# A change to a kernel

A Trainium2 kernel in Tile. Each change is traced through the code before it is run; then its result is given, and at the end why.

## The inputs

From the reference program:

~~~python
kernel_name = 'mk_adaln_d1_jaxref_r4_555c22'
~~~

The reference program's inputs, by name, type and shape:

~~~text
L0_attn_x: float32 [4, 512, 512]
L0_attn_Wq: float32 [512, 2048]
L0_attn_bq: float32 [2048]
L0_attn_Wk: float32 [512, 2048]
L0_attn_bk: float32 [2048]
L0_attn_Wv: float32 [512, 2048]
L0_attn_bv: float32 [2048]
L0_attn_Wo: float32 [2048, 512]
L0_attn_bo: float32 [512]
L0_ffn_gate_weight: float32 [8, 512]
L0_ffn_w_gate: float32 [8, 352, 512]
L0_ffn_w_up: float32 [8, 352, 512]
L0_ffn_w_down: float32 [8, 512, 352]
L0_ffn_sw_gate: float32 [704, 512]
L0_ffn_sw_up: float32 [704, 512]
L0_ffn_sw_down: float32 [512, 704]
L0_c: float32 [4, 512]
L0_wmod: float32 [512, 3072]
~~~

## The kernel

This version passes the check below. Parts that the changes do not touch are left out, as marked.

~~~python
from contextlib import ExitStack
import concourse.bass as bass
import concourse.tile as tile
from concourse import mybir
from concourse._compat import with_exitstack
from concourse.masks import make_causal_mask, make_identity
F32 = mybir.dt.float32
AF = mybir.ActivationFunctionType
ALU = mybir.AluOpType
AX = mybir.AxisListType
PSUM = bass.MemoryType.PSUM
P = 128
B, S, D = 4, 512, 512
H, DH = 16, 128
NE, F, NSH = 8, 352, 2
NC = D // P
NTB = S // P
GH = 2
NG = H // GH
QT = S // H
FCH = [(0, 128), (128, 128), (256, 96)]
FS = NSH * F
SCH = [(i * P, min(P, FS - i * P)) for i in range(-(-FS // P))]
EW = 2 * NC * F + len(FCH) * D
SW = 2 * NC * FS + len(SCH) * D
EGU = 2 * NC * F
TOPK = 2
CAP = B * S
NT = TOPK * B * S // P + NE - 1
NFILL = 5
NROW = NE * CAP + (NE - 1) * P
I32 = mybir.dt.int32
MASKED = -3.0e38
EPS = 1e-5
SA, CA, GA, SB, CB, GB = range(6)
@with_exitstack
def adaln_block_kernel(
    ctx: ExitStack,
    tc: tile.TileContext,
    x: bass.AP,
    wq: bass.AP,
    wk: bass.AP,
    wv: bass.AP,
    wo: bass.AP,
    bq: bass.AP,
    bk: bass.AP,
    bv: bass.AP,
    bo: bass.AP,
    cond: bass.AP,
    wmod: bass.AP,
    router: bass.AP,
    wexp: bass.AP,
    wshr: bass.AP,
    out: bass.AP,
):
    nc = tc.nc
    qscale = DH**-0.5
# ... lines 58 to 63 stand in the diff
    make_identity(nc, ident)
    cmask = const.tile([P, P], F32, name="cmask")
    make_causal_mask(nc, cmask, mask_val=MASKED)
    ones = const.tile([P, P], F32, name="ones")
    nc.gpsimd.memset(ones, 1.0)
    before = const.tile([P, P], F32, name="before")
    nc.gpsimd.affine_select(
        out=before,
        in_=ones,
        compare_op=ALU.is_gt,
        fill=0.0,
        base=0,
        pattern=[[1, P]],
        channel_multiplier=-1,
    )
    rank = const.tile([P, NE], F32, name="rank")
    slot0 = const.tile([P, NE], F32, name="slot0")
    full = const.tile([P, B * NTB], F32, name="full")
    ltri = const.tile([P, NE, NE], F32, name="ltri")
    tileno = const.tile([P, NT], F32, name="tileno")
    nc.gpsimd.memset(ltri, 0.0)
    for e in range(NE):
        nc.gpsimd.memset(rank[:, e : e + 1], float(NE - e))
        nc.gpsimd.memset(slot0[:, e : e + 1], float(CAP * e))
        nc.gpsimd.memset(ltri[:, e, : e + 1], 1.0)
    for k in range(B * NTB):
        nc.gpsimd.memset(full[:, k : k + 1], float(k * P))
    for i in range(NT):
        nc.gpsimd.memset(tileno[:, i : i + 1], float(i))
    nothing = const.tile([P, P], F32, name="nothing")
    nc.gpsimd.memset(nothing, 0.0)
    dram = ctx.enter_context(tc.tile_pool(name="dram", bufs=1, space=bass.MemoryType.DRAM))
    xs = dram.tile([NROW, D], F32, name="xs")
    ys = dram.tile([NT * P, D], F32, name="ys")
    cT = const.tile([P, NC, B], F32, name="cT")
    nc.sync.dma_start(out=cT, in_=cond)
    xres = const.tile([P, B * NTB, D], F32, name="xres")
    hT = const.tile([P, NC, B * S], F32, name="hT")
# ... lines 102 to 110 stand in the diff
    at = const.tile([P, B * NTB, NE], F32, name="at")
    seen = const.tile([P, B * NTB + 1, NE], F32, name="seen")
    nc.gpsimd.memset(seen[:, 0, :], 0.0)
    def load_x(b):
        nc.sync.dma_start(
# ... lines 116 to 174 stand in the diff
            nc.vector.bn_stats(st, xres[:, b * NTB + t, :])
            nc.vector.bn_aggr(mv[:, t, :], st)
        rstd = small.tile([P, NTB], F32, tag="rstd", name=f"rstd_{n}_{b}")
        nc.vector.tensor_scalar_add(rstd, mv[:, :, 1], EPS)
        nc.vector.reciprocal(rstd, rstd)
        nc.scalar.activation(rstd, rstd, AF.Sqrt)
        xh = work.tile([P, NTB, D], F32, tag="xh", bufs=1, name=f"xh_{n}_{b}")
        for t in range(NTB):
            nc.vector.tensor_scalar(
                xh[:, t, :],
                xres[:, b * NTB + t, :],
                mv[:, t, 0:1],
                rstd[:, t : t + 1],
# ... lines 188 to 200 stand in the diff
                nc.tensor.transpose(
                    pt[:, t * P : (t + 1) * P], xh[:, t, c * P : (c + 1) * P], ident
                )
            dst = hT[:, c, b * S : (b + 1) * S]
            if n == 2:
                nc.scalar.copy(dst, pt)
            else:
# ... lines 208 to 219 stand in the diff
        def t8(tag):
            return small.tile([P, NTB, NE], F32, tag=tag, bufs=2, name=f"{tag}_{b}")
        def t1(tag):
            return small.tile([P, NTB], F32, tag=tag, bufs=2, name=f"{tag}_{b}")
        pl = bank("pt", f"prt_{b}")[:, : NTB * NE].rearrange("p (t e) -> p t e", e=NE)
        for t in range(NTB):
            for c in range(NC):
                nc.tensor.matmul(
                    pl[:, t, :],
                    lhsT=hT[:, c, b * S + t * P : b * S + (t + 1) * P],
                    rhs=gwT[:, c, :],
                    start=(c == 0),
                    stop=(c == NC - 1),
                )
        sc, red = t8("sc"), t1("red")
        nc.vector.tensor_copy(sc, pl)
        nc.vector.tensor_reduce(red, sc, AX.X, ALU.max)
        nc.vector.tensor_tensor(sc, sc, bc(red), ALU.subtract)
        nc.scalar.activation(sc, sc, AF.Exp)
        nc.vector.tensor_reduce(red, sc, AX.X, ALU.add)
        nc.vector.reciprocal(red, red)
        nc.vector.tensor_tensor(sc, sc, bc(red), ALU.mult)
        blks = slice(b * NTB, (b + 1) * NTB)
        def top(k):
            best, first = t1(f"m{k}"), t1(f"f{k}")
            hot = hots[k][:, blks, :]
            nc.vector.tensor_reduce(best, sc, AX.X, ALU.max)
            nc.vector.tensor_tensor(hot, sc, bc(best), ALU.is_equal)
            nc.vector.tensor_tensor(
                hot, hot, rank.unsqueeze(1).to_broadcast([P, NTB, NE]), ALU.mult
            )
            nc.vector.tensor_reduce(first, hot, AX.X, ALU.max)
            nc.vector.tensor_tensor(hot, hot, bc(first), ALU.is_equal)
            return best, hot
        m1, hot1 = top(0)
        nc.vector.scalar_tensor_tensor(
# ... lines 256 to 261 stand in the diff
            k = b * NTB + t
            nc.vector.tensor_add(seen[:, k + 1, :], seen[:, k, :], hit[:, t, :])
        pr = bank("pt", f"prk_{b}")[:, : NTB * NE]
        nc.tensor.matmul(
            pr, lhsT=before, rhs=hit.rearrange("p t e -> p (t e)"), start=True, stop=False
        )
        nc.tensor.matmul(
            pr,
            lhsT=ones,
            rhs=seen[:, blks, :].rearrange("p t e -> p (t e)"),
            start=False,
            stop=True,
        )
        nc.vector.tensor_tensor(
            at[:, blks, :],
            pr.rearrange("p (t e) -> p t e", e=NE),
            slot0.unsqueeze(1).to_broadcast([P, NTB, NE]),
            ALU.add,
        )
        for k, hot in ((0, hot1), (1, hot2)):
            mine, slot = t8("mine"), t1("slot")
            nc.vector.tensor_mul(mine, hot, at[:, blks, :])
            nc.vector.tensor_reduce(slot, mine, AX.X, ALU.add)
            nc.vector.tensor_copy(slots[k][:, blks], slot)
            for t in range(NTB):
                sent = nc.gpsimd.indirect_dma_start(
                    out=xs,
                    out_offset=bass.IndirectOffsetOnAxis(
                        ap=slots[k][:, b * NTB + t : b * NTB + t + 1], axis=0
                    ),
                    in_=xh[:, t, :],
                    in_offset=None,
# ... lines 294 to 305 stand in the diff
        def over(a, n):
            return a.unsqueeze(1).to_broadcast([P, n, a.shape[1]])
        def each(a, n):
            return a.unsqueeze(2).to_broadcast([P, a.shape[1], n])
        pn = bank("pt", "pn")[:, :NE]
        nc.tensor.matmul(pn, lhsT=ones, rhs=seen[:, B * NTB, :], start=True, stop=True)
        count = t("count", NE)
        nc.vector.tensor_copy(count, pn)
        begun = t("begun", NE, B * NTB)
        nc.vector.tensor_tensor(
            begun, each(count, B * NTB), over(full, NE), ALU.is_gt
        )
        tiles = t("tiles", NE)
        nc.vector.tensor_reduce(tiles, begun, AX.X, ALU.add)
        upto = t("upto", NE, NE)
        nc.vector.tensor_tensor(upto, ltri, over(tiles, NE), ALU.mult)
        ends = t("ends", NE)
        nc.vector.tensor_reduce(ends, upto, AX.X, ALU.add)
        past = t("past", NT, NE)
        nc.vector.tensor_tensor(past, each(tileno, NE), over(ends, NT), ALU.is_ge)
        which = t("which", NT)
        nc.vector.tensor_reduce(which, past, AX.X, ALU.add)
        nc.vector.tensor_scalar_min(which, which, float(NE - 1))
        expert_of = t("expert_of", NT, dt=I32)
        nc.vector.tensor_copy(expert_of, which)
        step = t("step", NE)
        nc.vector.tensor_scalar(
            step, tiles, float(-P), float(CAP), op0=ALU.mult, op1=ALU.add
        )
        nc.vector.tensor_tensor(past, past, over(step, NT), ALU.mult)
        nc.vector.tensor_reduce(which, past, AX.X, ALU.add)
        nc.vector.scalar_tensor_tensor(
            which, tileno, float(P), which, op0=ALU.mult, op1=ALU.add
        )
        row_of = t("row_of", NT, dt=I32)
        nc.vector.tensor_copy(row_of, which)
        move = t("move", NE)
        nc.vector.tensor_sub(move, ends, tiles)
        nc.vector.scalar_tensor_tensor(
            move, move, float(P), slot0, op0=ALU.mult, op1=ALU.subtract
        )
        nc.vector.tensor_add(at, at, over(move, B * NTB))
        rows = []
        for k in range(TOPK):
            mine, row, found = t("mine", B * NTB, NE), t("row", B * NTB), t(f"rows{k}", B * NTB, dt=I32)
            nc.vector.tensor_mul(mine, hots[k], at)
            nc.vector.tensor_reduce(row, mine, AX.X, ALU.add)
            nc.vector.tensor_copy(found, row)
            rows.append(found)
        return expert_of, row_of, rows
    wqp = right.enter_context(tc.tile_pool(name="wq", bufs=1, side="right"))
    wq_sb = wqp.tile([P, NC, H * DH], F32, name="wq_sb")
    att = left.enter_context(tc.tile_pool(name="att", bufs=2))
    ga_bc = att.tile([P, B, D], F32, tag="ga_bc", bufs=1, name="ga_bc")
    def load_group(g):
        cols = slice(g * GH * DH, (g + 1) * GH * DH)
        wk_g = att.tile([P, NC, GH * DH], F32, tag="wk_g", name=f"wk_{g}")
        wv_g = att.tile([P, NC, GH * DH], F32, tag="wv_g", name=f"wv_{g}")
        wo_g = att.tile([P, GH, D], F32, tag="wo_g", name=f"wo_{g}")
        nc.sync.dma_start(out=wk_g, in_=wk[:, cols].rearrange("(c p) n -> p c n", p=P))
        nc.sync.dma_start(out=wv_g, in_=wv[:, cols].rearrange("(c p) n -> p c n", p=P))
        nc.sync.dma_start(out=wo_g, in_=wo[cols, :].rearrange("(h p) n -> p h n", p=P))
        return wk_g, wv_g, wo_g
    def project_q(g):
        qT = att.tile([P, B, GH * QT, H], F32, tag="qT", bufs=1, name=f"qT_{g}")
        for j in range(H):
            pq = bank("pj", f"pq_{g}_{j}")[:, : B * GH * QT]
            for c in range(NC):
                rows = hT[:, c, :].rearrange("p (b s) -> p b s", b=B)
                nc.tensor.matmul(
                    pq,
                    lhsT=wq_sb[:, c, j * DH : (j + 1) * DH],
                    rhs=rows[:, :, g * GH * QT : (g + 1) * GH * QT],
                    start=(c == 0),
                    stop=(c == NC - 1),
                )
            nc.vector.tensor_scalar(
                qT.rearrange("p b t j -> p (b t) j")[:, :, j],
                pq,
                bqT[:, j : j + 1],
                qscale,
                op0=ALU.add,
                op1=ALU.mult,
            )
        return qT.rearrange("p b t j -> p b (t j)")
    def project_v(g, b, wv_g):
        v = att.tile([P, NTB, GH * DH], F32, tag="v", name=f"v_{g}_{b}")
        for s2 in range(NTB // 2):
            pv = bank("pj", f"pv_{g}_{b}_{s2}")
            for s in range(2):
                for c in range(NC):
                    t0 = b * S + (2 * s2 + s) * P
                    nc.tensor.matmul(
                        pv[:, s * 256 : (s + 1) * 256],
# ... lines 400 to 402 left out
                        stop=(c == NC - 1),
                    )
            nc.scalar.copy(
                v[:, 2 * s2 : 2 * s2 + 2, :].rearrange("p s d -> p (s d)"), pv
            )
        return v
    QO = [i * (i + 1) // 2 * P for i in range(NTB)]
    KO = [0, 512, 896, 1152]
    def scores(g, b, hl, qT, wk_g):
        h = g * GH + hl
        pk = bank("pj", f"pk_{h}_{b}")
        for c in range(NC):
            nc.tensor.matmul(
                pk,
                lhsT=wk_g[:, c, hl * DH : (hl + 1) * DH],
                rhs=hT[:, c, b * S : (b + 1) * S],
                start=(c == 0),
                stop=(c == NC - 1),
            )
        kT = att.tile([P, S], F32, tag="kT", name=f"kT_{h}_{b}")
        nc.scalar.activation(kT, pk, AF.Identity, bias=bkT[:, h : h + 1])
        prob = att.tile([P, 10 * P], F32, tag="prob", name=f"prob_{h}_{b}")
        rsum = small.tile([P, NTB], F32, tag="rsum", name=f"rsum_{h}_{b}")
        for i in range(NTB):
            n = (i + 1) * P
            ps = bank("ps", f"ps_{h}_{b}_{i}")
            q0 = hl * S + i * P
            nc.tensor.matmul(
                ps[:, :n],
                lhsT=qT[:, b, q0 : q0 + P],
                rhs=kT[:, :n],
                start=True,
                stop=True,
            )
            nc.vector.tensor_add(ps[:, n - P : n], ps[:, n - P : n], cmask)
            nmax = small.tile([P, 1], F32, tag="nmax", name=f"nmax_{h}_{b}_{i}")
            nc.vector.tensor_reduce(nmax, ps[:, :n], AX.X, ALU.max, negate=True)
            nc.scalar.activation(
                prob[:, QO[i] : QO[i] + n],
                ps[:, :n],
                AF.Exp,
                bias=nmax,
                accum_out=rsum[:, i : i + 1],
            )
        nc.vector.reciprocal(rsum, rsum)
        for i in range(NTB):
            blk = prob[:, QO[i] : QO[i] + (i + 1) * P]
            nc.vector.tensor_scalar_mul(blk, blk, rsum[:, i : i + 1])
        return prob
    def attend(g, b, hl, prob, v):
        h = g * GH + hl
        probT = att.tile([P, 10 * P], F32, tag="probT", name=f"probT_{h}_{b}")
        for js in ((0,), (1,), (2, 3)):
            pt = bank("pt", f"ppt_{h}_{b}_{js[0]}")
            at = 0
            for j in js:
                for i in range(j, NTB):
                    nc.tensor.transpose(
                        pt[:, at : at + P],
                        prob[:, QO[i] + j * P : QO[i] + (j + 1) * P],
                        ident,
                    )
                    at += P
            dst = probT[:, KO[js[0]] : KO[js[0]] + at]
            if js[0] == 0:
                nc.vector.tensor_copy(dst, pt[:, :at])
            else:
                nc.scalar.copy(dst, pt[:, :at])
        po = bank("po", f"po_{h}_{b}")
        for j in range(NTB):
            nc.tensor.matmul(
                po[:, j * P :],
                lhsT=v[:, j, hl * DH : (hl + 1) * DH],
                rhs=probT[:, KO[j] : KO[j] + (NTB - j) * P],
                start=(j == 0),
                stop=(j == NTB - 1),
            )
        oT = att.tile([P, S], F32, tag="oT", bufs=3, name=f"oT_{h}_{b}")
        nc.scalar.activation(oT, po, AF.Identity, bias=bvT[:, h : h + 1])
        return oT
# ... lines 483 to 498 stand in the diff
            nc.vector.tensor_mul(gy, py, ga_bc[:, b, :])
            xt = xres[:, b * NTB + t, :]
            nc.gpsimd.tensor_add(xt, xt, gy)
# ... lines 502 to 510 stand in the diff
        if hl == GH - 1:
            project_out(g, b, state.pop("oT"), wo_g)
    pending = None
    norm_next = None
    shp = None
    for g in range(NG):
        wk_g, wv_g, wo_g = group
        if g + 1 < NG:
            group = load_group(g + 1)
        if 1 <= g <= NFILL:
            n = NROW // P // NFILL
            nc.sync.dma_start(
                out=xs[(g - 1) * n * P : g * n * P, :].rearrange(
                    "(p n) (c w) -> p (n c) w", p=P, w=P
                ),
                in_=nothing.unsqueeze(1).to_broadcast([P, n * NC, P]),
            )
        qT = project_q(g)
        if g == NG - 1:
            right.close()
            shp = right.enter_context(
                tc.tile_pool(name="shared", bufs=1, side="right")
            )
            ws = shp.tile([P, 2 * NC * FS], F32, name="ws")
            nc.sync.dma_start(out=ws, in_=wshr[:, : 2 * NC * FS])
        for b in range(B):
            v = project_v(g, b, wv_g)
            for hl in range(GH):
                prob = scores(g, b, hl, qT, wk_g)
                if pending is not None:
# ... lines 541 to 558 stand in the diff
        pu = bank("ps", f"pup_{b}_{k}")
        for w, ps in enumerate((pg, pu)):
            for c in range(NC):
                nc.tensor.matmul(
                    ps[:fn, :],
                    lhsT=sgu[:, w, c, f0 : f0 + fn],
                    rhs=hT[:, c, b * S : (b + 1) * S],
# ... lines 566 to 572 stand in the diff
        return hid
    sums = {}
    def shared_down(b, k, hid):
        fn = SCH[k][1]
        for t in range(NTB):
            if k == 0:
                sums[t] = bank("po" if t % 2 else "pt", f"pd_{b}_{t}")
            nc.tensor.matmul(
                sums[t],
                lhsT=hid[:fn, t * P : (t + 1) * P],
                rhs=sdn[:fn, k, :],
                start=(k == 0),
                stop=(k == len(SCH) - 1),
# ... lines 586 to 594 stand in the diff
    def other(i):
        if i < 2:
            return {}
        return dict(
            cond=expert[i] != expert[i - 2]
        )
    def load_in(i):
        expert[i] = e = nc.sync.value_load(
            expert_of[0:1, i : i + 1], min_val=0, max_val=NE - 1
        )
        nc.sync.dma_start(
            out=wgu[i % 2],
# ... lines 607 to 612 stand in the diff
        return xt
    def load_down(i):
        e = expert[i]
        nc.sync.dma_start(
            out=wdn[i % 2],
            in_=wexp[bass.ds(e, 1), :, EGU:].rearrange("o p w -> p (o w)"),
            **other(i),
        )
    def tile_in(i, xt):
        pt = bank("pt", f"pxt_{i}")
        for c in range(NC):
            nc.tensor.transpose(
                pt[:, c * P : (c + 1) * P], xt[:, c * P : (c + 1) * P], ident
            )
        xT = moe.tile([P, NC, P], F32, tag="xT", name=f"xT_{i}")
        nc.vector.tensor_copy(xT.rearrange("p c s -> p (c s)"), pt)
        return xT
    def tile_hidden(i, xT):
        pg = bank("pj", f"pgt_{i}")
        pu = bank("ps", f"put_{i}")
        for k, ps in enumerate((pg, pu)):
            for c in range(NC):
                at = (k * NC + c) * F
                nc.tensor.matmul(
                    ps[:, :F],
                    lhsT=xT[:, c, :],
                    rhs=wgu[i % 2][:, at : at + F],
                    start=(c == 0),
                    stop=(c == NC - 1),
                )
        sg = moe.tile([P, F], F32, tag="tsg", name=f"tsg_{i}")
        nc.scalar.activation(sg, pg[:, :F], AF.Silu)
        ht = moe.tile([P, F], F32, tag="ht", name=f"ht_{i}")
        nc.vector.tensor_mul(ht, sg, pu[:, :F])
        return ht
    def tile_turn(i, ht):
        pt = bank("pt", f"pht_{i}")
        for k, (f0, fn) in enumerate(FCH):
            nc.tensor.transpose(pt[:fn, k * P : (k + 1) * P], ht[:, f0 : f0 + fn], ident)
        hT_t = moe.tile([P, len(FCH), P], F32, tag="hTt", name=f"hTt_{i}")
        nc.vector.tensor_copy(
            hT_t[:, 0:2, :].rearrange("p k s -> p (k s)"), pt[:, : 2 * P]
        )
        nc.scalar.copy(hT_t[:96, 2, :], pt[:96, 2 * P : 3 * P])
        return hT_t
    def tile_down(i, hT_t):
        py = bank("po", f"pyt_{i}")
        for k, (_, fn) in enumerate(FCH):
            nc.tensor.matmul(
                py,
                lhsT=hT_t[:fn, k, :],
                rhs=wdn[i % 2][:fn, k * D : (k + 1) * D],
                start=(k == 0),
                stop=(k == len(FCH) - 1),
            )
        yt = moe.tile([P, D], F32, tag="yt", bufs=3, name=f"yt_{i}")
        nc.scalar.copy(yt, py)
# ... lines 670 to 729 stand in the diff
    import numpy as np
    import concourse.bacc as bacc
    from concourse.bass_utils import run_bass_kernel_spmd
    a = {k.removeprefix("L0_"): np.asarray(v) for k, v in inputs.items()}
    def per_head(v):
        return v.reshape(H, DH).T
    def by_chunk(w):
        e, k, n = w.shape
        c = -(-k // P)
        full = np.zeros((e, c * P, n), w.dtype)
        full[:, :k] = w
        return full.reshape(e, c, P, n).transpose(0, 2, 1, 3).reshape(e, P, c * n)
    def chunked(w):
        return w.T.reshape(NC, P, w.shape[0]).transpose(1, 0, 2)
    given = {
        "x": a["attn_x"],
        "wq": a["attn_Wq"],
        "wk": a["attn_Wk"],
        "wv": a["attn_Wv"],
        "wo": a["attn_Wo"],
        "bq": per_head(a["attn_bq"]),
        "bk": per_head(a["attn_bk"]),
        "bv": per_head(a["attn_bv"]),
        "bo": a["attn_bo"].reshape(1, D),
        "cond": chunked(a["c"]),
        "wmod": a["wmod"],
        "router": chunked(a["ffn_gate_weight"]),
        "wexp": np.concatenate(
            [
                by_chunk(a["ffn_w_gate"].transpose(0, 2, 1)),
                by_chunk(a["ffn_w_up"].transpose(0, 2, 1)),
                by_chunk(a["ffn_w_down"].transpose(0, 2, 1)),
            ],
            axis=2,
        ),
        "wshr": np.concatenate(
            [
                by_chunk(a["ffn_sw_gate"].T[None]),
                by_chunk(a["ffn_sw_up"].T[None]),
                by_chunk(a["ffn_sw_down"].T[None]),
            ],
            axis=2,
        )[0],
    }
    nc = bacc.Bacc("TRN2", target_bir_lowering=False, num_devices=1)
    arrays, args = {}, []
    for name, v in given.items():
        v = np.ascontiguousarray(v)
        arrays[f"in_{name}_dram"] = v
        args.append(
            nc.dram_tensor(
                f"in_{name}_dram", v.shape, mybir.dt.from_np(v.dtype), kind="ExternalInput"
            ).ap()
        )
    args.append(nc.dram_tensor("out_0_dram", (B, S, D), F32, kind="ExternalOutput").ap())
    with tile.TileContext(nc) as tc:
        adaln_block_kernel(tc, *args)
    r = run_bass_kernel_spmd(nc, [arrays], core_ids=[0])
    return r.results[0]["out_0_dram"]
~~~

## The check

Each version is built for the chip and then run in the instruction-level simulator with its race detector on. The run must end, and the outputs must be finite and agree with the reference within bounds. A version can fail by a data race, a semaphore race, a deadlock, NaN or inf, wrong values, a read of memory that it has not written, or a refusal by the build. The simulator fills memory that was never written with NaN and refuses most reads of bytes that still belong to an earlier tile. Tile gives a tile its slot at its first write; tiles of one tag take their slots in the order in which the code first writes them, while other ready work may be reordered; a deadlock over slots is found when the kernel is built.

## Change 1, to the kernel above

~~~diff
--- before.py
+++ after.py
@@ -58,6 +58,7 @@
     const = ctx.enter_context(tc.tile_pool(name="const", bufs=1))
     psum = ctx.enter_context(tc.tile_pool(name="psum", bufs=2, space=PSUM))
     small = ctx.enter_context(tc.tile_pool(name="small", bufs=4))
+    work = ctx.enter_context(tc.tile_pool(name="work", bufs=2))
     def bank(tag, name):
         return psum.tile([P, 512], F32, tag=tag, name=name)
     ident = const.tile([P, P], F32, name="ident")
@@ -102,9 +103,8 @@
     bqT = const.tile([P, H], F32, name="bqT")
     bkT = const.tile([P, H], F32, name="bkT")
     bvT = const.tile([P, H], F32, name="bvT")
-    bo_row = const.tile([1, D], F32, name="bo_row")
     gwT = const.tile([P, NC, NE], F32, name="gwT")
-    mod = const.tile([P, 6, NC, B], F32, name="mod")
+    mod = const.tile([P, 2, NC, B], F32, name="mod")
     hots = [const.tile([P, B * NTB, NE], F32, name=f"hots_{k}") for k in range(TOPK)]
     cw = [const.tile([P, B * NTB], F32, name=f"cw_{k}") for k in range(TOPK)]
     slots = [const.tile([P, B * NTB], I32, name=f"slots_{k}") for k in range(TOPK)]
@@ -116,59 +116,65 @@
             out=xres[:, b * NTB : (b + 1) * NTB, :],
             in_=x[b].rearrange("(t p) d -> p t d", p=P),
         )
-    def gate_rows(dst, sec, b):
-        pg = bank("pj", f"pg_{sec}_{b}")
+    mod_rows = dram.tile([6, B, D], F32, name="mod_rows")
+    cs = small.tile([P, NC, B], F32, tag="cs", bufs=1, name="cs")
+    nc.scalar.activation(cs, cT, AF.Silu)
+    def load_wmod(pool, tag, sec):
+        wm = pool.tile([P, NC, D], F32, tag=tag, bufs=1, name=f"wm_{sec}")
+        nc.sync.dma_start(
+            out=wm,
+            in_=wmod[:, sec * D : (sec + 1) * D].rearrange("(c p) n -> p c n", p=P),
+        )
+        return wm
+    def modulate(sec, wm):
+        pm = bank("pj", f"pm_{sec}")[:B, :]
         for c in range(NC):
-            rep = small.tile([P, P], F32, tag="rep", name=f"rep_{sec}_{b}_{c}")
-            nc.vector.tensor_scalar_mul(rep, ones, mod[:, sec, c, b : b + 1])
             nc.tensor.matmul(
-                pg[:, c * P : (c + 1) * P], lhsT=rep, rhs=ident, start=True, stop=True
-            )
-        nc.scalar.copy(dst, pg)
-    with tc.tile_pool(name="wmod", bufs=2) as wmp:
-        cs = small.tile([P, NC, B], F32, tag="cs", name="cs")
-        nc.scalar.activation(cs, cT, AF.Silu)
-        for n, sec in enumerate((SA, CA, GA, SB, CB, GB)):
-            wm = wmp.tile([P, NC, D], F32, tag="wm", name=f"wm_{sec}")
-            nc.sync.dma_start(
-                out=wm,
-                in_=wmod[:, sec * D : (sec + 1) * D].rearrange("(c p) n -> p c n", p=P),
-            )
-            if n < B:
-                load_x(n)
-            pm = bank("pj", f"pm_{sec}")
-            for m in range(NC):
-                for c in range(NC):
-                    nc.tensor.matmul(
-                        pm[:, m * B : (m + 1) * B],
-                        lhsT=wm[:, c, m * P : (m + 1) * P],
-                        rhs=cs[:, c, :],
-                        start=(c == 0),
-                        stop=(c == NC - 1),
-                    )
-            dst = mod[:, sec].rearrange("p m b -> p (m b)")
-            pv = pm[:, : NC * B]
-            if sec in (CA, CB):
-                nc.vector.tensor_scalar_add(dst, pv, 1.0)
-            elif sec in (SA, SB):
-                nc.vector.tensor_copy(dst, pv)
-            else:
-                g = small.tile([P, NC * B], F32, tag="g", name=f"g_{sec}")
-                nc.vector.tensor_copy(g, pv)
-                sgn = small.tile([P, NC * B], F32, tag="sgn", name=f"sgn_{sec}")
-                nc.vector.tensor_scalar(sgn, g, 0.0, 2.0, op0=ALU.is_ge, op1=ALU.mult)
-                neg = small.tile([P, NC * B], F32, tag="neg", name=f"neg_{sec}")
-                nc.vector.tensor_scalar_mul(neg, g, -1.0)
-                nc.vector.tensor_max(g, g, neg)
-                nc.vector.tensor_scalar_max(g, g, 0.25)
-                nc.vector.tensor_scalar_add(sgn, sgn, -1.0)
-                nc.vector.tensor_mul(dst, sgn, g)
-    for dst, src in ((bqT, bq), (bkT, bk), (bvT, bv), (bo_row, bo), (gwT, router)):
+                pm, lhsT=cs[:, c, :], rhs=wm[:, c, :], start=(c == 0), stop=(c == NC - 1)
+            )
+        row = work.tile([B, D], F32, tag="gy", name=f"row_{sec}")
+        if sec in (CA, CB):
+            nc.vector.tensor_scalar_add(row, pm, 1.0)
+        elif sec in (SA, SB):
+            nc.vector.tensor_copy(row, pm)
+        else:
+            sgn = work.tile([B, D], F32, tag="gy", name=f"sgn_{sec}")
+            nc.vector.tensor_scalar(sgn, pm, 0.0, 2.0, op0=ALU.is_ge, op1=ALU.mult)
+            nc.vector.tensor_scalar_mul(row, pm, -1.0)
+            nc.vector.tensor_max(row, row, pm)
+            nc.vector.tensor_scalar_max(row, row, 0.25)
+            nc.vector.tensor_scalar_add(sgn, sgn, -1.0)
+            nc.vector.tensor_mul(row, row, sgn)
+        if sec in (SA, CA):
+            pt = bank("pt", f"pmt_{sec}")
+            for c in range(NC):
+                nc.tensor.transpose(
+                    pt[:, c * B : (c + 1) * B], row[:, c * P : (c + 1) * P], ident[:B, :B]
+                )
+            nc.vector.tensor_copy(
+                mod[:, sec].rearrange("p c b -> p (c b)"), pt[:, : NC * B]
+            )
+        else:
+            nc.sync.dma_start(out=mod_rows[sec], in_=row)
+    def spread(dst, sec, b=None):
+        if b is None:
+            src = mod_rows[sec].unsqueeze(0).to_broadcast([P, B, D])
+        else:
+            src = mod_rows[sec, b : b + 1, :].to_broadcast([P, D])
+        nc.sync.dma_start(out=dst, in_=src)
+    with tc.tile_pool(name="wmod", bufs=1) as wmp:
+        first = [load_wmod(wmp, "wm0", SA)]
+        load_x(0)
+        first.append(load_wmod(wmp, "wm1", CA))
+        for b in range(1, B):
+            load_x(b)
+        modulate(SA, first[0])
+        modulate(CA, first[1])
+    for dst, src in ((bqT, bq), (bkT, bk), (bvT, bv), (gwT, router)):
         nc.sync.dma_start(out=dst, in_=src)
     right = ExitStack()
     left = ExitStack()
-    work = left.enter_context(tc.tile_pool(name="work", bufs=2))
-    def layer_norm(b, scale_sec, shift_sec, n, shp=None):
+    def normed(b, n):
         mv = small.tile([P, NTB, 2], F32, tag="mv", name=f"mv_{n}_{b}")
         for t in range(NTB):
             st = small.tile([P, 6], F32, tag="st", name=f"st_{n}_{b}_{t}")
@@ -188,13 +194,8 @@
                 op0=ALU.subtract,
                 op1=ALU.mult,
             )
-        if n == 2:
-            rows = shp.tile([P, 2, D], F32, tag="rows", name=f"rows_{b}")
-            gate_rows(rows[:, 0, :], scale_sec, b)
-            gate_rows(rows[:, 1, :], shift_sec, b)
-            for t in range(NTB):
-                nc.vector.tensor_mul(xh[:, t, :], xh[:, t, :], rows[:, 0, :])
-                nc.gpsimd.tensor_add(xh[:, t, :], xh[:, t, :], rows[:, 1, :])
+        return xh
+    def turn(b, n, xh):
         for c in range(NC):
             pt = bank("pt", f"pln_{n}_{b}_{c}")
             for t in range(NTB):
@@ -208,12 +209,18 @@
                 nc.vector.tensor_scalar(
                     dst,
                     pt,
-                    mod[:, scale_sec, c, b : b + 1],
-                    mod[:, shift_sec, c, b : b + 1],
+                    mod[:, CA, c, b : b + 1],
+                    mod[:, SA, c, b : b + 1],
                     op0=ALU.mult,
                     op1=ALU.add,
                 )
-        return xh
+    def by_rows(b, shp, xh):
+        rows = [shp.tile([P, D], F32, tag=f"rows{k}", name=f"rows{k}_{b}") for k in range(2)]
+        spread(rows[0], CB, b)
+        spread(rows[1], SB, b)
+        for t in range(NTB):
+            nc.vector.tensor_mul(xh[:, t, :], xh[:, t, :], rows[0])
+            nc.gpsimd.tensor_add(xh[:, t, :], xh[:, t, :], rows[1])
     def bc(a):
         return a.unsqueeze(2).to_broadcast([P, NTB, NE])
     def route(b, xh):
@@ -256,6 +263,13 @@
             sc, hot1, -2.0, sc, op0=ALU.mult, op1=ALU.add
         )
         m2, hot2 = top(1)
+        den = t1("den")
+        nc.vector.tensor_add(den, m1, m2)
+        nc.vector.tensor_scalar_add(den, den, 1e-20)
+        nc.vector.reciprocal(den, den)
+        nc.vector.tensor_mul(cw[0][:, blks], m1, den)
+        nc.vector.tensor_mul(cw[1][:, blks], m2, den)
+        yield
         hit = t8("hit")
         nc.vector.tensor_add(hit, hot1, hot2)
         for t in range(NTB):
@@ -294,12 +308,7 @@
                 )
                 tc.declare_no_dep(sent.ins, group="sent", reason="no two tokens share a slot")
                 tc.add_to_no_dep_group("sent", sent.ins)
-        den = t1("den")
-        nc.vector.tensor_add(den, m1, m2)
-        nc.vector.tensor_scalar_add(den, den, 1e-20)
-        nc.vector.reciprocal(den, den)
-        nc.vector.tensor_mul(cw[0][:, blks], m1, den)
-        nc.vector.tensor_mul(cw[1][:, blks], m2, den)
+        yield
     def plan_tiles(shp):
         def t(tag, *dims, dt=F32):
             return shp.tile([P, *dims], dt, tag=tag, name=tag)
@@ -483,16 +492,12 @@
     def project_out(g, b, oTs, wo_g):
         for t in range(NTB):
             py = bank("po", f"py_{g}_{b}_{t}")
-            if g == 0:
-                nc.tensor.matmul(
-                    py, lhsT=ones[0:1, :], rhs=bo_row, start=True, stop=False
-                )
             for hl in range(GH):
                 nc.tensor.matmul(
                     py,
                     lhsT=oTs[hl][:, t * P : (t + 1) * P],
                     rhs=wo_g[:, hl, :],
-                    start=(g > 0 and hl == 0),
+                    start=(hl == 0),
                     stop=(hl == GH - 1),
                 )
             gy = work.tile([P, D], F32, tag="gy", name=f"gy_{g}_{b}_{t}")
@@ -502,9 +507,19 @@
     group = load_group(0)
     nc.sync.dma_start(out=wq_sb, in_=wq.rearrange("(c p) n -> p c n", p=P))
     for b in range(B):
-        layer_norm(b, CA, SA, 1)
+        turn(b, 1, normed(b, 1))
+    modulate(GA, load_wmod(work, "xh", GA))
+    spread(ga_bc, GA)
+    bo_bc = work.tile([P, D], F32, tag="gbo", name="bo_bc")
+    nc.sync.dma_start(out=bo_bc, in_=bo.to_broadcast([P, D]))
     for b in range(B):
-        gate_rows(ga_bc[:, b, :], GA, b)
+        gbo = work.tile([P, D], F32, tag="gbo", name=f"gbo_{b}")
+        nc.gpsimd.tensor_mul(gbo, bo_bc, ga_bc[:, b, :])
+        for t in range(NTB):
+            xt = xres[:, b * NTB + t, :]
+            nc.gpsimd.tensor_add(xt, xt, gbo)
+    for sec in (SB, CB, GB):
+        modulate(sec, load_wmod(work, "xh", sec))
     state = {}
     def second_half(g, b, hl, prob, v, wo_g):
         state.setdefault("oT", []).append(attend(g, b, hl, prob, v))
@@ -541,18 +556,17 @@
                     second_half(*pending)
                 pending = (g, b, hl, prob, v, wo_g)
                 if g == NG - 1 and hl == 1 and b > 0:
-                    route(b - 1, layer_norm(b - 1, CB, SB, 2, shp))
+                    xh = normed(b - 1, 2)
+                    by_rows(b - 1, shp, xh)
+                    turn(b - 1, 2, xh)
+                    for _ in route(b - 1, xh):
+                        pass
     second_half(*pending)
-    route(B - 1, layer_norm(B - 1, CB, SB, 2, shp))
-    expert_of, row_of, rows = plan_tiles(shp)
     left.close()
     moe = left.enter_context(tc.tile_pool(name="moe", bufs=2, reuse_waits="tile"))
     gb_bc = moe.tile([P, B, D], F32, tag="gb_bc", bufs=1, name="gb_bc")
-    for b in range(B):
-        gate_rows(gb_bc[:, b, :], GB, b)
     sgu = ws.rearrange("p (w c f) -> p w c f", w=2, c=NC)
     sdn = moe.tile([P, len(SCH), D], F32, tag="sdn", bufs=1, name="sdn")
-    nc.scalar.dma_start(out=sdn.rearrange("p k d -> p (k d)"), in_=wshr[:, 2 * NC * FS :])
     def shared_hidden(b, k):
         f0, fn = SCH[k]
         pg = bank("pj", f"pga_{b}_{k}")
@@ -566,7 +580,7 @@
                     start=(c == 0),
                     stop=(c == NC - 1),
                 )
-        sg = moe.tile([P, S], F32, tag="sg", name=f"sg_{b}_{k}")
+        sg = work.tile([P, S], F32, tag="gbo", name=f"sg_{b}_{k}")
         nc.scalar.activation(sg[:fn, :], pg[:fn, :], AF.Silu)
         hid = moe.tile([P, S], F32, tag="hid", bufs=3, name=f"hid_{b}_{k}")
         nc.vector.tensor_mul(hid[:fn, :], sg[:fn, :], pu[:fn, :])
@@ -586,9 +600,11 @@
             )
             if k == len(SCH) - 1:
                 bt = b * NTB + t
-                sy = moe.tile([P, D], F32, tag="sy", name=f"sy_{bt}")
+                sy = work.tile([P, D], F32, tag="gy", name=f"sy_{bt}")
                 nc.vector.tensor_mul(sy, sums.pop(t), gb_bc[:, b, :])
                 nc.gpsimd.tensor_add(xres[:, bt, :], xres[:, bt, :], sy)
+                if b >= half:
+                    finish(bt)
     wgu = [moe.tile([P, EGU], F32, tag=f"wgu{j}", bufs=1, name=f"wgu{j}") for j in range(2)]
     wdn = [moe.tile([P, EW - EGU], F32, tag=f"wdn{j}", bufs=1, name=f"wdn{j}") for j in range(2)]
     expert = {}
@@ -607,6 +623,7 @@
             in_=wexp[bass.ds(e, 1), :, :EGU].rearrange("o p w -> p (o w)"),
             **other(i),
         )
+    def load_rows(i):
         r = nc.sync.value_load(row_of[0:1, i : i + 1], min_val=0, max_val=NROW - P)
         xt = moe.tile([P, D], F32, tag="xt", bufs=3, name=f"xt_{i}")
         nc.sync.dma_start(out=xt, in_=xs[bass.ds(r, P), :])
@@ -670,60 +687,99 @@
         return yt
     def keep(i, yt):
         nc.sync.dma_start(out=ys[i * P : (i + 1) * P, :], in_=yt)
-    def shared(bs):
+    half = B // 2
+    def finish(bt):
+        b, t = divmod(bt, NTB)
+        nc.sync.dma_start(out=out[b, t * P : (t + 1) * P, :], in_=xres[:, bt, :])
+    y_sb = []
+    def fetch(n, bt):
+        if not y_sb:
+            y_sb.append(work.tile([P, 2, TOPK, D], F32, tag="xh", bufs=1, name="y_sb"))
+        y = y_sb[0][:, n % 2]
+        for k in range(TOPK):
+            nc.gpsimd.indirect_dma_start(
+                out=y[:, k, :],
+                out_offset=None,
+                in_=ys,
+                in_offset=bass.IndirectOffsetOnAxis(ap=rows[k][:, bt : bt + 1], axis=0),
+            )
+    def combine(n, bt):
+        b = bt // NTB
+        y1, y2 = (y_sb[0][:, n % 2, k, :] for k in range(TOPK))
+        nc.vector.tensor_scalar_mul(y1, y1, cw[0][:, bt : bt + 1])
+        nc.vector.scalar_tensor_tensor(
+            y2, y2, cw[1][:, bt : bt + 1], y1, op0=ALU.mult, op1=ALU.add
+        )
+        nc.vector.tensor_mul(y2, y2, gb_bc[:, b, :])
+        nc.gpsimd.tensor_add(xres[:, bt, :], xres[:, bt, :], y2)
+        if b < half:
+            finish(bt)
+    ENG = mybir.EngineType
+    with tc.manual_schedule(engines={ENG.PE, ENG.DVE, ENG.Activation, ENG.SP}):
+        nc.sync.dma_start(
+            out=sdn.rearrange("p k d -> p (k d)"), in_=wshr[:, 2 * NC * FS :]
+        )
+        spread(gb_bc, GB)
+        steps = [(b, k) for b in range(B) for k in range(len(SCH))]
+        first, rest = steps[: len(steps) // 2], steps[len(steps) // 2 :]
         last = None
-        for b in bs:
-            for k in range(len(SCH)):
-                hid = shared_hidden(b, k)
-                if last is not None:
-                    shared_down(*last)
-                last = (b, k, hid)
+        for n, step in enumerate(first):
+            hid = shared_hidden(*step)
+            if last is not None:
+                shared_down(*last)
+            last = (*step, hid)
+            if n == 0:
+                xh = normed(B - 1, 2)
+                by_rows(B - 1, shp, xh)
+            elif n == 2:
+                turn(B - 1, 2, xh)
+            elif n == 3:
+                routing = route(B - 1, xh)
+                next(routing)
+            elif n == 5:
+                next(routing)
+                expert_of, row_of, rows = plan_tiles(shp)
+            elif n == 7:
+                load_in(0)
+                load_in(1)
+                load_down(0)
+                load_down(1)
+            elif n == 10:
+                xts = {0: load_rows(0), 1: load_rows(1)}
         shared_down(*last)
-    half = B // 2
-    shared(range(half))
-    with tc.manual_schedule(engines={mybir.EngineType.SP}):
-        xts = {0: load_in(0)}
         turned = {0: tile_in(0, xts.pop(0))}
-        held, flat, made = {}, {}, {}
-        for i in range(NT + 2):
-            if 1 <= i <= NT:
-                flat[i - 1] = tile_turn(i - 1, held.pop(i - 1))
+        flat, made = {}, {}
+        for i in range(NT + 1):
             if i < NT:
-                load_down(i)
-                if i + 1 < NT:
-                    xts[i + 1] = load_in(i + 1)
-            if i >= 2:
-                keep(i - 2, made.pop(i - 2))
-            if i < NT:
-                held[i] = tile_hidden(i, turned.pop(i))
+                ht = tile_hidden(i, turned.pop(i))
+                if i + 2 < NT:
+                    load_in(i + 2)
+                    xts[i + 2] = load_rows(i + 2)
                 if i + 1 < NT:
                     turned[i + 1] = tile_in(i + 1, xts.pop(i + 1))
-            if 1 <= i <= NT:
-                made[i - 1] = tile_down(i - 1, flat.pop(i - 1))
-    def combine(b):
-        for t in range(NTB):
-            bt = b * NTB + t
-            got = []
-            for k in range(TOPK):
-                y = moe.tile([P, D], F32, tag="y", bufs=4, name=f"y_{bt}_{k}")
-                nc.gpsimd.indirect_dma_start(
-                    out=y,
-                    out_offset=None,
-                    in_=ys,
-                    in_offset=bass.IndirectOffsetOnAxis(ap=rows[k][:, bt : bt + 1], axis=0),
-                )
-                got.append(y)
-            y1, y2 = got
-            nc.vector.tensor_scalar_mul(y1, y1, cw[0][:, bt : bt + 1])
-            nc.vector.scalar_tensor_tensor(
-                y2, y2, cw[1][:, bt : bt + 1], y1, op0=ALU.mult, op1=ALU.add
-            )
-            nc.vector.tensor_mul(y2, y2, gb_bc[:, b, :])
-            nc.vector.tensor_add(y2, y2, xres[:, bt, :])
-            nc.sync.dma_start(out=out[b, t * P : (t + 1) * P, :], in_=y2)
-    shared(range(half, B))
-    for b in range(B):
-        combine(b)
+            if i >= 1:
+                yt = tile_down(i - 1, flat.pop(i - 1))
+                if i + 1 < NT:
+                    load_down(i + 1)
+                keep(i - 1, yt)
+            if i < NT:
+                flat[i] = tile_turn(i, ht)
+        order = [bt for b in (2, 3, 0, 1) for bt in range(b * NTB, (b + 1) * NTB)]
+        last = None
+        for n, step in enumerate(rest):
+            hid = shared_hidden(*step)
+            if n == 0:
+                fetch(0, order[0])
+                fetch(1, order[1])
+            elif n <= len(order) // 2:
+                for m in (2 * n - 2, 2 * n - 1):
+                    combine(m, order[m])
+                    if m + 2 < len(order):
+                        fetch(m + 2, order[m + 2])
+            if last is not None:
+                shared_down(*last)
+            last = (*step, hid)
+        shared_down(*last)
     left.close()
     right.close()
 def kernel(**inputs):
~~~

### Trace

1. The diff, in order.
 - `work` pool (bufs=2) moves up beside `small` and outlives `left.close()`.
 - `bo_row` goes; `mod` shrinks to [P, 2, NC, B].
 - `gate_rows` becomes `modulate`, `load_wmod` and `spread`: DRAM tile `mod_rows` [6, B, D], banks `pj` and `pt`, tag `gy`.
 - `layer_norm` splits into `normed`, `turn` (bank `pt`) and `by_rows` (tags `rows0`, `rows1` in `shp`).
 - `route` becomes a generator with two yields; `den` moves up.
 - `project_out` loses the bias matmul; `gbo` adds bo times the gate to `xres` on GpSimd.
 - `sg` and `sy` move to `work` tags `gbo` and `gy`; `load_in` splits off `load_rows`.
 - The tail becomes one `manual_schedule` over PE, DVE, Activation and SP, with the last batch's norm, turn and routing inside the first half of the shared expert, the tile loop next, and `fetch`/`combine` in the second half (`y_sb`, tag `xh`).

2. Do the `modulate` values reach `mod` and `mod_rows` correctly? `pm` is [4, 512] in one bank, from `lhsT=cs[:, c, :]` (128 by 4) and `rhs=wm[:, c, :]`, with start at c=0 and stop at c=3. SA=0 and CA=1 fit the two rows of `mod`; the transposes give 4 columns each, 16 in all, matching `pt[:, : NC * B]`. In the gate branch `row` is written as minus pm, then `tensor_max(row, row, pm)` gives the magnitude, with one PSUM input per instruction. `sgn` and `row` are two tiles of `gy`, which has two slots. GA, SB, CB and GB are written to `mod_rows` before any `spread` reads them. The values are sound.

3. Can tag `gbo` starve? `bo_bc` holds one slot through b=3, because `tensor_mul(gbo, bo_bc, ...)` reads it each time. `gbo_0` takes the other; `gbo_1` needs `gbo_0` released, which follows its four GpSimd adds. Slots come from a free pool, so `bo_bc` does not block them. The bias is added to `xres` after every `normed(b, 1)` in program order. That matches ga*(o+bo).

4. Does space grow? In the attention phase `gbo` adds 4096 bytes, while `rep` (4 x 512 = 2048), `bo_row` (2048), four-slot `g`, `sgn` and `neg` (64 bytes a slot), three slots of `cs` and four rows of `mod` go. The net is not positive. In the last phase `work` adds 8 + 4 + 4 = 16 KiB and `moe` loses `sg` 4, `sy` 4 and `y` 8 KiB. That balances.

5. PSUM slots. `bank` allocates [P, 512] F32, which is 2 KiB, or one bank. The tags are `pt`, `pj`, `ps` and `po` at bufs=2, so 8 banks, which is all of PSUM per the Trainium skill's PSUM page. Each tag therefore has exactly two slots.

6. Who holds `pt` in the shared expert? `shared_down` at k == 0 runs `sums[t] = bank("po" if t % 2 else "pt", f"pd_{b}_{t}")` for t = 0..3: t=0 and t=2 take both `pt` slots, t=1 and t=3 take both `po` slots. Each accumulates with `start=(k == 0)` and `stop=(k == len(SCH) - 1)`. FS = 704, so SCH has 6 chunks and the stop is k=5. The only evacuation is `tensor_mul(sy, sums.pop(t), ...)` at k=5, so the slots come free no earlier than that.

7. The first loop by hand: `steps` has 24 entries; `first` holds (0,0)..(1,5).
 - n=0: `shared_hidden(0,0)`, which uses `pj` and `ps`; no down yet; then `normed(3, 2)` and `by_rows`, with no bank.
 - n=1: `shared_hidden(0,1)`, then `shared_down(0,0)`: `pd_0_0` and `pd_0_2` fill `pt`, and `pd_0_1` and `pd_0_3` fill `po`.
 - n=2: `shared_hidden(0,2)`, `shared_down(0,1)`, then `turn(B - 1, 2, xh)`, whose first line per chunk is `pt = bank("pt", f"pln_{n}_{b}_{c}")`, written by `nc.tensor.transpose`.
 - n=6: `shared_down(0,5)`, the first point where `pd_0_*` are finished.
 Is there a `pt` slot at n=2? Both belong to `pd_0_0` and `pd_0_2`, whose remaining accessors are the matmuls for k=2..5, issued at n=3..6.

8. Could the transposes be put off until after n=6? The block is `tc.manual_schedule(engines={ENG.PE, ENG.DVE, ENG.Activation, ENG.SP})`, so PE keeps the written order. The transposes of `turn` stand on PE ahead of `shared_down(0,2)`. They wait for a `pt` release; that release waits for matmuls behind them on the same engine. The cycle closes on PE alone. The PE reorder window named by the Trainium skill pulls only LDWEIGHTS ahead, while matmuls stay in order, so the chip offers no escape either.

9. Could earlier `pt` tiles explain a free slot? The tiles before were attention `ppt` banks, already released for `pd_0_0` to be written. No third slot exists. The same shape recurs at n=3 with `prt_3` from `route` and at n=5 with `prk_3` and `pn`, all on `pt` while `pd_0_*` are live. In the earlier version route and plan stood before `shared(range(half))`, so they never met open sums.

10. The remaining places. In the tile loop, `pxt`, `pht` and `pyt` come after `shared_down(*last)` has drained b=1, so they are clear. In the second half, `combine` uses no bank; at n=1 to 8 it covers 16 blocks, and bt 8..11 are combined by n=2, before `finish` at n=6. `y_sb` reuses the 8 KiB `xh` slot after the sends; its two halves alternate, and each `fetch` after the first two follows the `combine` of its half. `load_down(i + 1)` follows `tile_down(i - 1)`, the last reader of that `wdn` half. These close.

11. Weighed: values, spaces and the DRAM hand-off hold, but at n=2 the pinned PE order asks for a third `pt` bank while the two that exist wait on later PE work. It is certain on every schedule that respects the block, and precedes any output. The forecast is a deadlock over PSUM slots, most likely found while building.

Verdict before the run: it deadlocks (chance of passing: 4 in 100).

### Result

The version deadlocked.

~~~text
DeadlockException: Deadlock detected!
Tile pln_2_3_0_7299 (needed by I-7300, InstMatmult from kernel.py::202) is waiting for a slot of tag 'pt' of pool 'psum' (bufs=2); all of that tag's slots are held by pd_0_0_7273, pd_0_2_7277.
If the tiles on a line above must be live at the same time, raise bufs= for their tag or give some of them another tag.
  line 841, in kernel: with tile.TileContext(nc) as tc:
~~~

## Trying a fix

Steps 7 to 9 found it: `pln_2_3_0` waits for `pt` (bufs=2), held by `pd_0_0` and `pd_0_2`. The banks of `turn`, `prt_3`, `prk_3` and `pn` need a tag without open sums; `pj`, drained within each `shared_hidden`, serves and keeps the interleaving.

~~~diff
--- before.py
+++ after.py
@@ -198,5 +198,5 @@
     def turn(b, n, xh):
         for c in range(NC):
-            pt = bank("pt", f"pln_{n}_{b}_{c}")
+            pt = bank("pj", f"pln_{n}_{b}_{c}")
             for t in range(NTB):
                 nc.tensor.transpose(
@@ -229,5 +229,5 @@
         def t1(tag):
             return small.tile([P, NTB], F32, tag=tag, bufs=2, name=f"{tag}_{b}")
-        pl = bank("pt", f"prt_{b}")[:, : NTB * NE].rearrange("p (t e) -> p t e", e=NE)
+        pl = bank("pj", f"prt_{b}")[:, : NTB * NE].rearrange("p (t e) -> p t e", e=NE)
         for t in range(NTB):
             for c in range(NC):
@@ -276,5 +276,5 @@
             k = b * NTB + t
             nc.vector.tensor_add(seen[:, k + 1, :], seen[:, k, :], hit[:, t, :])
-        pr = bank("pt", f"prk_{b}")[:, : NTB * NE]
+        pr = bank("pj", f"prk_{b}")[:, : NTB * NE]
         nc.tensor.matmul(
             pr, lhsT=before, rhs=hit.rearrange("p t e -> p (t e)"), start=True, stop=False
@@ -317,5 +317,5 @@
         def each(a, n):
             return a.unsqueeze(2).to_broadcast([P, a.shape[1], n])
-        pn = bank("pt", "pn")[:, :NE]
+        pn = bank("pj", "pn")[:, :NE]
         nc.tensor.matmul(pn, lhsT=ones, rhs=seen[:, B * NTB, :], start=True, stop=True)
         count = t("count", NE)
~~~

Each `pga` bank is read by its Silu before the next `pj` tile is written, and each moved bank is evacuated by a copy or add before the next step, so the written order always leaves a `pj` slot. PSUM stays at eight banks. The attention phase now shares `pj` with `pk`, `pv` and `pq`, all drained in order. The remaining risk is a fault in the tile loop or in the `xh` reuse by `y_sb`, hidden so far. Chance of passing: 82 in 100.

The patched version passed the check.

The run confirms that moving the four banks to `pj` cures the fault for the check; the patched version was not run on a chip. The four edits ran together, so none is proven alone. The interleaving stays. What is given up is separation: norm transposes, routing and plan now share two `pj` slots with `pga` and `pgt`; outside the block, norm transposes and routing also share them with `pm`, `pq`, `pk` and `pv`.

## Why change 1 failed

By Tile's rule a slot is held until its tile's last accessor, and `manual_schedule` fixes the order of PE. A tag whose slots are all held by open sums therefore cannot serve a PE write placed before the matmuls that close those sums.

On a chip. The build stops while the instructions are being ordered, so no program exists and nothing reaches a chip.

The trace in hindsight. Steps 6 to 8 decided it, and the message bears out their waiter and holders.

Step 8 is false in "The cycle closes on PE alone": the release also needs DVE's `tensor_mul(sy, sums.pop(t), ...)` after the k=5 matmul, as step 6 had said. The cycle is PE, DVE, PE. Step 7 is false in the same way where it names only the matmuls for k=2..5 as the remaining accessors: that `tensor_mul` is the last one.

Step 9's later requests would have met the same held slots; the patched version moves them along with the transposes. Step 11 left open when it would show: the exception was raised while building, at `with tile.TileContext(nc) as tc:`. The sums themselves could stay open, as the patched version passes with them unchanged.

To carry over. When work is interleaved into an accumulation under a manual order for PE, list every PSUM tag the inserted calls take and check that each call can get a slot without waiting for work that the order puts behind it. An open sum holds its slot up to its evacuation.
